# Causal grouped-query attention and sparsemax-routed LoRA feed-forward, each with residual layernorm

A Trainium2 kernel in Tile, and a series of changes to it. Each change is traced through the code, then its result is given.

The kernel walks 64 units, one per key-value group, batch and 128-row query tile: `unit_a` forms scores and softmax, `unit_b` multiplies by V one step later, and `unit_c` adds the output projection into `acc` two steps later. Float32 attention operands are divided by a power of two from `scales` and split into F16 `hi` and `lo` halves, so that three matmuls stand for one; group 0 instead starts from unscaled F32R halves and takes its scales in `CK`. Projections for the next group are traced between units, and weight loading and splitting run as generators in `jobs`, the first of which each `advance` call resumes by one step. PSUM is divided among the tags `pj`, `S`, `PV` and `wo`, and Tile orders engines and slot reuse from the traced accesses. Finished rows of the last group enter the `ffn` generators, which normalise, route, apply the feed-forward matmuls and store.

## The reference

~~~python
import numpy as np
import jax
import jax.numpy as jnp
def _softmax(x, axis=-1):
    return jax.nn.softmax(x, axis=axis)
def _gelu(x):
    return jax.nn.gelu(x, approximate=True)
def _silu(x):
    return jax.nn.silu(x)
def _sigmoid(x):
    return jax.nn.sigmoid(x)
def _layernorm(x, axis=-1, eps=1e-05):
    m = jnp.mean(x, axis=axis, keepdims=True)
    v = jnp.var(x, axis=axis, keepdims=True)
    return (x - m) / jnp.sqrt(v + eps)
def _scatter_add(tgt, idx, src, axis=0):
    return tgt.at[idx].add(src)
def _segment_sum(src, seg, n):
    return jax.ops.segment_sum(src, seg, n)
kernel_name = 'mk_seq_postln_d1_jaxref_r8_14a54f'
def setup_inputs(seed: int=0):
    np.random.seed(seed)
    _w = jnp.asarray
    def _L0_attn_setup():
        import jax, jax.numpy as jnp
        import numpy as np
        HIDDEN = 512
        NUM_HEADS = 32
        NUM_KV_HEADS = 8
        HEAD_DIM = 128
        key = jax.random.key(seed)
        k0, k1, k2, k3, k4 = jax.random.split(key, 5)
        B, S = (1, 256)
        s = 0.02
        return {'hidden_states': jax.random.normal(k0, (B, S, HIDDEN), dtype=jnp.float32), 'Wq': jax.random.normal(k1, (HIDDEN, NUM_HEADS * HEAD_DIM), dtype=jnp.float32) * s, 'Wk': jax.random.normal(k2, (HIDDEN, NUM_KV_HEADS * HEAD_DIM), dtype=jnp.float32) * s, 'Wv': jax.random.normal(k3, (HIDDEN, NUM_KV_HEADS * HEAD_DIM), dtype=jnp.float32) * s, 'Wo': jax.random.normal(k4, (NUM_HEADS * HEAD_DIM, HIDDEN), dtype=jnp.float32) * s}
    _L0_attn_in = _L0_attn_setup()
    def _L0_ffn_setup():
        import jax, jax.numpy as jnp
        import numpy as np
        def sparsemax(z):
            E = z.shape[-1]
            z_sorted = -jnp.sort(-z, axis=-1)
            z_cum = jnp.cumsum(z_sorted, axis=-1)
            k = jnp.arange(1, E + 1, dtype=z.dtype)
            support = 1.0 + k * z_sorted > z_cum
            k_z = jnp.sum(support, axis=-1, keepdims=True)
            tau_sum = jnp.take_along_axis(z_cum, k_z.astype(jnp.int32) - 1, axis=-1)
            tau = (tau_sum - 1.0) / k_z.astype(z.dtype)
            return jnp.maximum(z - tau, 0.0)
        key = jax.random.key(seed)
        ks = jax.random.split(key, 6)
        B, S, D_IN, D_OUT, E, R = (8, 256, 512, 512, 8, 16)
        x = jax.random.normal(ks[0], (B, S, D_IN), dtype=jnp.float32)
        W_base = jax.random.normal(ks[1], (D_OUT, D_IN), dtype=jnp.float32) * D_IN ** (-0.5)
        b_base = jax.random.normal(ks[2], (D_OUT,), dtype=jnp.float32) * 0.01
        W_router = jax.random.normal(ks[3], (E, D_IN), dtype=jnp.float32) * D_IN ** (-0.5)
        b_router = jnp.zeros((E,), dtype=jnp.float32)
        lora_A = jax.random.normal(ks[4], (E, D_IN, R), dtype=jnp.float32) * D_IN ** (-0.5)
        lora_B = jnp.zeros((E, R, D_OUT), dtype=jnp.float32)
        return {'x': x, 'W_base': W_base, 'b_base': b_base, 'W_router': W_router, 'b_router': b_router, 'lora_A': lora_A, 'lora_B': lora_B}
    _L0_ffn_in = _L0_ffn_setup()
    _d = {'L0_attn_hidden_states': _L0_attn_in['hidden_states'], 'L0_attn_Wq': _L0_attn_in['Wq'], 'L0_attn_Wk': _L0_attn_in['Wk'], 'L0_attn_Wv': _L0_attn_in['Wv'], 'L0_attn_Wo': _L0_attn_in['Wo'], 'L0_ffn_W_base': _L0_ffn_in['W_base'], 'L0_ffn_b_base': _L0_ffn_in['b_base'], 'L0_ffn_W_router': _L0_ffn_in['W_router'], 'L0_ffn_b_router': _L0_ffn_in['b_router'], 'L0_ffn_lora_A': _L0_ffn_in['lora_A'], 'L0_ffn_lora_B': _L0_ffn_in['lora_B']}
    _x0 = _d['L0_attn_hidden_states']
    _d['L0_attn_hidden_states'] = jax.random.normal(jax.random.fold_in(jax.random.key(seed), 1), (2, 512, 512), dtype=_x0.dtype)
    del _x0
    return _d
def reference(L0_attn_hidden_states, L0_attn_Wq, L0_attn_Wk, L0_attn_Wv, L0_attn_Wo, L0_ffn_W_base, L0_ffn_b_base, L0_ffn_W_router, L0_ffn_b_router, L0_ffn_lora_A, L0_ffn_lora_B):
    def _L0_attn_ref(hidden_states, Wq, Wk, Wv, Wo):
        import jax, jax.numpy as jnp
        import numpy as np
        HIDDEN = 512
        NUM_HEADS = 32
        NUM_KV_HEADS = 8
        HEAD_DIM = 128
        B, S, _ = hidden_states.shape
        n_rep = NUM_HEADS // NUM_KV_HEADS
        q = (hidden_states @ Wq).reshape(B, S, NUM_HEADS, HEAD_DIM).transpose(0, 2, 1, 3)
        k = (hidden_states @ Wk).reshape(B, S, NUM_KV_HEADS, HEAD_DIM).transpose(0, 2, 1, 3)
        v = (hidden_states @ Wv).reshape(B, S, NUM_KV_HEADS, HEAD_DIM).transpose(0, 2, 1, 3)
        k = jnp.repeat(k, n_rep, axis=1)
        v = jnp.repeat(v, n_rep, axis=1)
        scale = HEAD_DIM ** (-0.5)
        scores = jnp.einsum('bhqd,bhkd->bhqk', q, k) * scale
        causal = jnp.tril(jnp.ones((S, S), dtype=bool))
        scores = jnp.where(causal[None, None], scores, jnp.float32(-jnp.inf))
        probs = jax.nn.softmax(scores, axis=-1)
        out = jnp.einsum('bhqk,bhkd->bhqd', probs, v)
        out = out.transpose(0, 2, 1, 3).reshape(B, S, NUM_HEADS * HEAD_DIM)
        return out @ Wo
    def _L0_ffn_ref(x, W_base, b_base, W_router, b_router, lora_A, lora_B):
        import jax, jax.numpy as jnp
        import numpy as np
        def sparsemax(z):
            E = z.shape[-1]
            z_sorted = -jnp.sort(-z, axis=-1)
            z_cum = jnp.cumsum(z_sorted, axis=-1)
            k = jnp.arange(1, E + 1, dtype=z.dtype)
            support = 1.0 + k * z_sorted > z_cum
            k_z = jnp.sum(support, axis=-1, keepdims=True)
            tau_sum = jnp.take_along_axis(z_cum, k_z.astype(jnp.int32) - 1, axis=-1)
            tau = (tau_sum - 1.0) / k_z.astype(z.dtype)
            return jnp.maximum(z - tau, 0.0)
        base_out = jnp.einsum('bsd,od->bso', x, W_base) + b_base
        logits = jnp.einsum('bsd,ed->bse', x, W_router) + b_router
        weights = sparsemax(logits)
        h = jnp.einsum('bsd,edr->bser', x, lora_A)
        expert_out = jnp.einsum('bser,bse,ero->bso', h, weights, lora_B)
        return base_out + expert_out
    x = L0_attn_hidden_states
    x = _layernorm(x + _L0_attn_ref(x, L0_attn_Wq, L0_attn_Wk, L0_attn_Wv, L0_attn_Wo), axis=-1)
    x = _layernorm(x + _L0_ffn_ref(x, L0_ffn_W_base, L0_ffn_b_base, L0_ffn_W_router, L0_ffn_b_router, L0_ffn_lora_A, L0_ffn_lora_B), axis=-1)
    return x
_drawn_inputs = setup_inputs
def setup_inputs(seed=0):
    import zlib
    import numpy as np
    out = dict(_drawn_inputs(seed))
    spreads = {'L0_ffn_b_router': (0.0, 0.525), 'L0_ffn_lora_B': (0.0, 0.1)}
    factors = {'L0_attn_Wq': 4.558, 'L0_attn_Wk': 4.49, 'L0_ffn_b_base': 8.0}
    for name, (base, spread) in spreads.items():
        noise = np.random.default_rng([zlib.crc32(name.encode()), seed]).standard_normal(out[name].shape)
        drawn = base * np.exp(spread * noise) if base else spread * noise
        out[name] = jnp.asarray(drawn.astype(out[name].dtype))
    for name, factor in factors.items():
        out[name] = (out[name] * factor).astype(out[name].dtype)
    return out
~~~

## The kernel

This version passes the check below.

~~~python
from contextlib import ExitStack, nullcontext
import concourse.bass as bass
import concourse.tile as tile
from concourse import mybir
from concourse.masks import make_identity
from concourse._compat import with_exitstack
F32 = mybir.dt.float32
F32R = mybir.dt.float32r
F16 = mybir.dt.float16
I32 = mybir.dt.int32
BF16 = mybir.dt.bfloat16
AF = mybir.ActivationFunctionType
ALU = mybir.AluOpType
AX = mybir.AxisListType
P = 128
NB, S, HID = 2, 512, 512
NT = S // P
KC = HID // P
NG = 8
HPG = 4
NE, NR = 8, 16
NL = NE * NR + NE
NRAW = 10
NQ = 6
SCALE = float(P) ** -0.5
NEG = -1.0e30
BIG = 3.0e38
EPS = 1e-5
TOP = 15
CUT = 2.0**-18
@with_exitstack
def kernel_body(
    ctx: ExitStack,
    tc: tile.TileContext,
    x: bass.AP,
    xt: bass.AP,
    wq: bass.AP,
    wk: bass.AP,
    wv: bass.AP,
    wo: bass.AP,
    w_base: bass.AP,
    lar_in: bass.AP,
    bias_in: bass.AP,
    lora_b: bass.AP,
    out: bass.AP,
):
    nc = tc.nc
    const = ctx.enter_context(tc.tile_pool(name="const", bufs=1))
    sb = ctx.enter_context(tc.tile_pool(name="sb", bufs=1))
    ps = ctx.enter_context(tc.tile_pool(name="ps", bufs=1, space=bass.MemoryType.PSUM))
    x_rows = x.rearrange("b (t p) d -> (b t) p d", p=P)
    out_rows = out.rearrange("b (t p) d -> (b t) p d", p=P)
    warm = const.tile([P, S], BF16, tag="warm", name="warm")
    nc.vector.memset(warm, 0.0)
    wps = ps.tile([P, S], F32, tag="PV", name="wps", bufs=1)
    for j in range(6):
        nc.tensor.matmul(wps, warm[:, :P], warm, start=True, stop=True)
    ident = const.tile([P, P], F32, tag="ident", name="ident")
    make_identity(nc, ident)
    mask = const.tile([P, S], F32, tag="mask", name="mask")
    nc.gpsimd.memset(mask, 0.0)
    nc.gpsimd.affine_select(
        out=mask[:, S - P : S], in_=mask[:, S - P : S], pattern=[[-1, P]],
        compare_op=ALU.is_ge, fill=NEG, base=0, channel_multiplier=1,
    )
    cmh = const.tile([P, 1], F32, tag="cmh", name="cmh")
    nc.gpsimd.memset(cmh, -0.5)
    ones = const.tile([P, P], F32, tag="ones", name="ones")
    nc.gpsimd.memset(ones, 1.0)
    acc = {}
    def f(ap):
        return ap.bitcast(F32)
    hist = []
    def sync_load(dst, src):
        with tc.issue_after(hist[-2]) if len(hist) > 1 else nullcontext():
            return nc.sync.dma_start(dst, src)
    def sync_transpose(dst, src):
        hist.append(nc.sync.dma_start_transpose(dst, src).ins)
    def load_raw(src, name):
        raw = sb.tile([P, 512], F32, tag="raw", name=f"raw_{name}", bufs=NRAW)
        sync_load(raw, src if len(src.shape) == 2 else src.rearrange("p a c -> p (a c)"))
        return raw
    def split(hi, lo, view):
        nc.gpsimd.tensor_scalar(hi, view, 1.0, 1.0, ALU.mult, ALU.mult)
        nc.gpsimd.tensor_tensor(lo, view, f(hi), ALU.subtract)
    def split16(hi, lo, view, by, fast=False):
        if fast:
            nc.scalar.activation(hi, view, AF.Copy, scale=by)
        nc.gpsimd.tensor_scalar(view, view, by, 1.0, ALU.mult, ALU.mult)
        if not fast:
            nc.gpsimd.tensor_scalar(hi, view, 1.0, 1.0, ALU.mult, ALU.mult)
        nc.gpsimd.tensor_tensor(lo, view, hi, ALU.subtract)
    def amax(dst, view):
        nc.vector.tensor_reduce(dst, view, AX.X, ALU.max, apply_absolute_value=True)
    def scales(sc, mx, n, name, tag="pj"):
        sq = sb.tile([P, 8], F32, tag="sq", name=f"sq{name}", bufs=2)
        nc.vector.tensor_tensor(sq[:, :n], mx, mx, ALU.mult)
        tot = ps.tile([P, 8], F32, tag=tag, name=f"tot{name}", bufs=4 if tag == "S" else 2)
        mm = nc.tensor.matmul(tot[:, :n], ones, sq[:, :n], start=True, stop=True)
        nc.vector.tensor_scalar(
            sc[:, 1, :n].bitcast(I32), tot[:, :n].bitcast(I32), 24, 23,
            ALU.logical_shift_right, ALU.logical_shift_left,
        )
        nc.vector.tensor_scalar(sc[:, 0, :n], sc[:, 1, :n], 2.0**-109, 2.0 ** (64 - TOP), ALU.max, ALU.mult)
        last = nc.vector.reciprocal(sc[:, 1, :n], sc[:, 0, :n])
        return mm.ins, last.ins
    W, SC = {}, {}
    def source(g, j):
        if j < 4:
            return wq[g * HPG + j]
        if j < 6:
            return (wk, wv)[j - 4][g]
        r0 = (g * HPG + j - 6) * P
        return wo[r0 : r0 + P, :]
    def w_tile(g, j):
        shape = [P, 2, KC, P] if j < 6 else [P, 2, HID]
        tag, bufs = ("w", 12) if j < 6 else ("wo", 8)
        W[(g, j)] = sb.tile(shape, F16, tag=tag, name=f"w{g}_{j}", bufs=bufs)
        return [W[(g, j)][:, q].rearrange("p a c -> p (a c)") if j < 6 else W[(g, j)][:, q] for q in range(2)]
    def prepare(g, js):
        raws = [load_raw(source(g, j), f"{g}_{j}") for j in js]
        yield
        name = f"{g}_{js[0]}"
        rows = js[0] >= 6
        mx = sb.tile([P, 8], F32, tag="mx", name=f"mx{name}", bufs=2)
        for k, (j, raw) in enumerate(zip(js, raws)):
            j = k + 1 if rows else j
            amax(mx[:, j : j + 1], raw)
            if k % 2:
                yield
        sc = sb.tile([P, 2, 8], F32, tag="sc", name=f"sc{name}", bufs=8)
        if rows:
            amax(mx[:, 0:1], mx[:, 1:5])
        scales(sc, mx[:, : 1 if rows else 6], 1 if rows else 6, name)
        SC[(g, rows)] = sc
        yield
        for k, (j, raw) in enumerate(zip(js, raws)):
            j = 0 if rows else j
            split16(*w_tile(g, js[k]), raw, sc[:, 1, j : j + 1], g == 0)
            if k % 2:
                yield
    def run(gen):
        for _ in gen:
            pass
    xT, XS, CK = {}, {}, {}
    def load_xT(b, tag, bufs):
        raws = []
        for c in range(KC):
            raw = sb.tile([P, S], F32, tag=tag, name=f"xraw{b}_{c}_{tag}", bufs=bufs)
            if b == 0 and tag == "acc" and c % 2:
                nc.scalar.dma_start(raw, xt[b, :, c, :])
            else:
                sync_load(raw, xt[b, :, c, :])
            raws.append(raw)
        return raws
    def halves(tags, name, shape):
        return [sb.tile(shape, F32R, tag=t, name=f"{name}{q}", bufs=n) for q, (t, n) in enumerate(tags)]
    def split32(hi, lo, view, engine):
        nc.scalar.copy(hi, view)
        return engine.tensor_tensor(lo, view, f(hi), ALU.subtract).ins
    def x_factors(b, sc, col):
        xs = sb.tile([P, 4], F32, tag=f"xs{b}", name=f"xs{b}")
        t = sc[:, 0, col : col + 1]
        nc.vector.tensor_scalar(xs[:, 0:1], t, t, -SCALE / CUT**2, ALU.mult, ALU.mult)
        nc.vector.tensor_scalar(xs[:, 1:2], t, 1 / CUT, None, ALU.mult)
        XS[b] = (xs[:, 0:1], xs[:, 1:2], sc[:, 1, col : col + 1])
        ck = sb.tile([P, 8], F32, tag=f"ck{b}", name=f"ck{b}")
        nc.vector.tensor_scalar(
            ck[:, :6], SC[(0, False)][:, 1, :6], sc[:, 1, col : col + 1], CUT, ALU.mult, ALU.mult
        )
        CK[b] = ck
    def convert_x(b):
        raws = load_xT(b, "raw", NRAW)
        yield
        xT[b] = sb.tile([P, 2, KC, S], F16, tag=f"xT{b}", name=f"xT{b}")
        for c in range(KC):
            split16(xT[b][:, 0, c, :], xT[b][:, 1, c, :], raws[c], XS[b][2], True)
            if c % 2:
                yield
    def load_x(b):
        for t in range(b * NT, b * NT + NT):
            acc[t] = sb.tile([P, HID], F32, tag="acc", name=f"acc{t}", bufs=8)
            sync_load(acc[t], x_rows[t])
    def mm3(dst, pairs, first=True, last=True):
        n = len(pairs)
        for j, (a, b) in enumerate(pairs):
            nc.tensor.matmul(dst, a, b, start=first and j == 0, stop=last and j == n - 1)
    def cut_psum(hi, lo, psrc, by):
        nc.scalar.activation(hi, psrc, AF.Copy, scale=by)
        return nc.vector.scalar_tensor_tensor(lo, psrc, by, hi, ALU.mult, ALU.subtract).ins
    KT, QT, VT, LM = {}, {}, {}, {}
    WR, XR = {}, {}
    def project(dst, g, b, j):
        pairs = []
        for c in range(KC):
            if g:
                w2, x2 = W[(g, j)], xT[b]
                wh, wl, xh, xl = w2[:, 0, c, :], w2[:, 1, c, :], x2[:, 0, c, :], x2[:, 1, c, :]
            else:
                wh, wl, xh, xl = (a[:, c, :] for a in (*WR[j], *XR[b]))
            pairs += [(wh, xh), (wh, xl), (wl, xh)]
        mm3(dst, pairs)
    def cut(b, g, j):
        return CUT if g else CK[b][:, j : j + 1]
    def factors(g, b):
        lm = sb.tile([P, 8], F32, tag="lm", name=f"lm{g}_{b}", bufs=3)
        sc = SC[(g, False)]
        nc.vector.tensor_scalar(lm[:, 4:5], sc[:, 0, 4:5], XS[b][0], None, ALU.mult)
        nc.vector.tensor_scalar(lm[:, 0:4], sc[:, 0, 0:4], lm[:, 4:5], -(2.0**-80), ALU.mult, ALU.min)
        LM[(g, b)] = lm
    def pj(name, tag="pj"):
        return ps.tile([P, S], F32, tag=tag, name=name, bufs={"pj": 2, "S": 4}.get(tag, 1))
    def mul_k(g, b, tag="pj"):
        pk = pj(f"pk{g}_{b}", tag)
        project(pk, g, b, 4)
        return pk
    def end_k(g, b, pk):
        k2 = sb.tile([P, 2, S], F16, tag="K", name=f"k{g}_{b}", bufs=2)
        cut_psum(k2[:, 0, :], k2[:, 1, :], pk, cut(b, g, 4))
        KT[(g, b)] = k2
    def mul_q(g, b, h, tag="pj"):
        pq = pj(f"pq{g}_{b}_{h}", tag)
        project(pq, g, b, h)
        return pq
    def end_q(g, b, h, pq):
        q2 = sb.tile([P, 2, S], F16, tag="Q", name=f"q{g}_{b}_{h}", bufs=NQ)
        QT[(g, b, h)] = q2
        return cut_psum(q2[:, 0, :], q2[:, 1, :], pq, cut(b, g, h))
    def mul_v(g, b, tag="pj"):
        pv = pj(f"pvp{g}_{b}", tag)
        project(pv, g, b, 5)
        return pv
    def end_v(g, b, pv):
        v2 = sb.tile([P, 2, S], F16, tag="V2", name=f"v2{g}_{b}")
        cut_psum(v2[:, 0, :], v2[:, 1, :], pv, cut(b, g, 5))
        vt = sb.tile([P, 2 * NT, P], F16, tag="VT", name=f"vt{g}_{b}", bufs=2)
        sync_transpose(vt, v2.rearrange("p a s -> p (a s)"))
        VT[(g, b)] = vt
    def proj(g, b, j):
        if j == 4:
            factors(g, b)
            end_k(g, b, mul_k(g, b))
        elif j == 5:
            end_v(g, b, mul_v(g, b))
        else:
            end_q(g, b, j, mul_q(g, b, j))
    PT = {}
    def unit_a(g, b, i):
        n = P * (i + 1)
        k2, lm = KT[(g, b)], LM[(g, b)]
        phl = sb.tile([P, 2, HPG, n], F16, tag="PHL", name=f"phl{g}_{b}_{i}", bufs=2)
        es = []
        st = sb.tile([P, 4, HPG], F32, tag="ast", name=f"ast{g}_{b}_{i}", bufs=3)
        for h in range(HPG):
            q2 = QT[(g, b, h)]
            sc = ps.tile([P, S], F32, tag="S", name=f"s{g}_{b}_{i}_{h}", bufs=4)
            qs = slice(i * P, (i + 1) * P)
            mm3(sc[:, :n], [
                (q2[:, 0, qs], k2[:, 0, :n]),
                (q2[:, 0, qs], k2[:, 1, :n]),
                (q2[:, 1, qs], k2[:, 0, :n]),
            ])
            nc.vector.tensor_tensor_reduce(
                out=sc[:, :n], in0=sc[:, :n], in1=mask[:, S - n :], scale=lm[:, h : h + 1], scalar=BIG,
                op0=ALU.add, op1=ALU.min, accum_out=st[:, 0, h : h + 1],
            )
            nc.scalar.activation(
                sc[:, :n], sc[:, :n], AF.Exp, bias=st[:, 0, h : h + 1], scale=-1.0, accum_out=st[:, 1, h : h + 1]
            )
            es.append(sc)
            if h % 2 == 0:
                continue
            nc.vector.reciprocal(st[:, 2, h - 1 : h + 1], st[:, 1, h - 1 : h + 1])
            rec = st[:, 2, h - 1 : h + 1]
            nc.vector.scalar_tensor_tensor(st[:, 3, h - 1 : h + 1], rec, 32768.0, rec, ALU.mult, ALU.max)
            for j in (h - 1, h):
                cut_psum(phl[:, 0, j, :], phl[:, 1, j, :], es[j][:, :n], st[:, 3, j : j + 1])
        pt = sb.tile([P, 2, HPG, i + 1, P], F16, tag="PT", name=f"pt{g}_{b}_{i}", bufs=2)
        sync_transpose(
            pt.rearrange("p a h t q -> p (a h t) q"), phl.rearrange("p a h n -> p (a h n)")
        )
        PT[(g, b, i)] = pt
    OT = {}
    def unit_b(g, b, i):
        vt = VT[(g, b)]
        pt = PT.pop((g, b, i))
        pv = ps.tile([P, HPG, P], F32, tag="PV", name=f"pv{g}_{b}_{i}")
        pairs = []
        for kt in range(i + 1):
            vh, vl = vt[:, kt, :], vt[:, NT + kt, :]
            pairs += [(vh, pt[:, 0, :, kt, :]), (vh, pt[:, 1, :, kt, :]), (vl, pt[:, 0, :, kt, :])]
        mm3(pv, pairs)
        o2 = sb.tile([P, 2, HPG, P], F16, tag="O", name=f"o{g}_{b}_{i}", bufs=2)
        cut_psum(o2[:, 0], o2[:, 1], pv, 2.0**-15)
        OT[(g, b, i)] = o2
    def out_factor(g, b):
        lm = LM[(g, b)]
        nc.vector.tensor_scalar(
            lm[:, 7:8], SC[(g, False)][:, 0, 5:6], XS[b][1], SC[(g, True)][:, 0, 0:1], ALU.mult, ALU.mult
        )
    def unit_c(g, b, i, first):
        o2 = OT.pop((g, b, i))
        if first:
            out_factor(g, b)
        pw = ps.tile([P, HID], F32, tag="wo", name=f"pw{g}_{b}_{i}", bufs=1)
        pairs = []
        for h in range(HPG):
            w2 = W[(g, 6 + h)]
            pairs += [(o2[:, 0, h, :], w2[:, 0, :]), (o2[:, 0, h, :], w2[:, 1, :]), (o2[:, 1, h, :], w2[:, 0, :])]
        mm3(pw, pairs)
        a = acc[b * NT + i]
        nc.vector.scalar_tensor_tensor(a, pw, LM[(g, b)][:, 7:8], a, ALU.mult, ALU.add)
    F = {}
    def ffn_setup():
        base = [sb.tile([P, KC, HID], F32R, tag=f"base{q}", name=f"base{q}") for q in range(2)]
        for c in range(KC):
            split(base[0][:, c, :], base[1][:, c, :], load_raw(w_base[:, c, :], f"base{c}"))
            yield
        lar = sb.tile([P, KC, NL], F32, tag="lar", name="lar")
        sync_load(lar, lar_in)
        F["base"], F["lar"] = base, lar
        lb = sb.tile([P, 2, HID], F32R, tag="lorab", name="lorab")
        split(lb[:, 0, :], lb[:, 1, :], load_raw(lora_b, "lorab"))
        F["lb"] = lb
        bias = sb.tile([P, HID + NE], F32, tag="ffnbias", name="ffnbias")
        sync_load(bias, bias_in.broadcast_to([P, HID + NE]))
        F["bias"] = bias
        kk = sb.tile([P, NE], F32, tag="karr", name="karr")
        for e in range(NE):
            nc.gpsimd.memset(kk[:, e : e + 1], float(e + 1))
        F["k"] = kk
    def behind(engine):
        return tc.issue_after(next(i for i in reversed(nc.cur_bb.bb.instructions) if i.engine == engine))
    def layernorm(dst, src, name, tail):
        st = sb.tile([P, 12], F32, tag="lnst", name=f"ln{name}", bufs=2)
        nc.vector.bn_stats(st[:, 0:6], src)
        nc.vector.bn_aggr(st[:, 6:8], st[:, 0:6])
        nc.vector.tensor_scalar(st[:, 9:10], st[:, 7:8], EPS, None, ALU.add)
        with tc.high_priority():
            nc.gpsimd.tensor_tensor(st[:, 8:9], st[:, 9:10], cmh, ALU.pow)
        yield
        with nullcontext() if tail else behind(mybir.EngineType.DVE):
            nc.vector.tensor_scalar(dst, src, st[:, 6:7], st[:, 8:9], ALU.subtract, ALU.mult)
    def ffn(t, tail):
        base, lar, lb, bias, kk = F["base"], F["lar"], F["lb"], F["bias"], F["k"]
        a = acc[t]
        yield from layernorm(a, a, f"a{t}", tail)
        px = ps.tile([P, KC, P], F32, tag="S" if tail else "wo", name=f"px{t}", bufs=4 if tail else 1)
        for c in range(KC):
            nc.tensor.transpose(px[:, c, :], a[:, c * P : (c + 1) * P], ident)
        xf = sb.tile([P, KC, P], F32, tag="xf", name=f"xf{t}")
        x2 = sb.tile([P, 2, KC, P], F32R, tag="x2", name=f"x2{t}")
        nc.scalar.copy(xf, px)
        nc.scalar.copy(x2[:, 0], px)
        nc.vector.tensor_tensor(x2[:, 1], px, f(x2[:, 0]), ALU.subtract)
        nc.gpsimd.tensor_tensor(a, a, bias[:, :HID], ALU.add)
        yield
        pb = ps.tile([P, NL], F32, tag="S" if tail else "pj", name=f"pb{t}", bufs=4 if tail else 2)
        mm3(pb, [(xf[:, c, :], lar[:, c, :]) for c in range(KC)])
        def base_part():
            pa = ps.tile([P, HID], F32, tag="pj", name=f"pa{t}", bufs=2)
            pairs = []
            for c in range(KC):
                xh, xl = x2[:, 0, c, :], x2[:, 1, c, :]
                pairs += [(xh, base[0][:, c, :]), (xh, base[1][:, c, :]), (xl, base[0][:, c, :])]
            mm3(pa, pairs, last=False)
            return pa
        if tail:
            pa = base_part()
        r = sb.tile([P, 6, NE], F32, tag="rt", name=f"rt{t}", bufs=2)
        s = sb.tile([P, 4], F32, tag="rs", name=f"rs{t}", bufs=2)
        z, zs, zc, sup, tmp, w = (r[:, j, :] for j in range(6))
        nc.vector.tensor_tensor(z, pb[:, NE * NR :], bias[:, HID:], ALU.add)
        nc.vector.max(zs, z)
        nc.vector.tensor_tensor_scan(zc, zs, zs, 0.0, ALU.add, ALU.bypass)
        nc.vector.tensor_tensor(tmp, zs, kk, ALU.mult)
        nc.vector.scalar_tensor_tensor(sup, tmp, 1.0, zc, ALU.add, ALU.is_gt, accum_out=s[:, 0:1])
        nc.vector.scalar_tensor_tensor(tmp, kk, s[:, 0:1], zc, ALU.is_equal, ALU.mult, accum_out=s[:, 1:2])
        nc.vector.reciprocal(s[:, 3:4], s[:, 0:1])
        nc.vector.tensor_scalar(s[:, 2:3], s[:, 1:2], -1.0, s[:, 3:4], ALU.add, ALU.mult)
        nc.vector.tensor_scalar(w, z, s[:, 2:3], 0.0, ALU.subtract, ALU.max)
        hw = sb.tile([P, NE, NR], F32, tag="hw", name=f"hw{t}")
        nc.vector.tensor_tensor(
            hw, pb[:, : NE * NR].rearrange("p (e r) -> p e r", e=NE),
            w.unsqueeze(2).broadcast_to([P, NE, NR]), ALU.mult,
        )
        yield
        ph = ps.tile([P, P], F32, tag="S" if tail else "wo", name=f"phw{t}", bufs=4 if tail else 1)
        nc.tensor.transpose(ph, hw.rearrange("p e r -> p (e r)"), ident)
        h2 = sb.tile([P, 2, P], F32R, tag="h2", name=f"h2{t}")
        nc.scalar.copy(h2[:, 0, :], ph)
        nc.vector.tensor_tensor(h2[:, 1, :], ph, f(h2[:, 0, :]), ALU.subtract)
        yield
        if not tail:
            pa = base_part()
        mm3(pa, [(h2[:, 0, :], lb[:, 0, :]), (h2[:, 0, :], lb[:, 1, :]), (h2[:, 1, :], lb[:, 0, :])], first=False)
        nc.vector.tensor_tensor(a, a, pa, ALU.add)
        y = sb.tile([P, HID], F32, tag="y", name=f"y{t}", bufs=2)
        yield from layernorm(y, a, f"b{t}", tail)
        nc.sync.dma_start(out_rows[t], y)
        yield
    live = []
    def step_ffn(one=False):
        for gen in live[:1] if one else live[::-1]:
            if next(gen, "end") == "end":
                live.remove(gen)
    groups = [(g, b) for g in range(NG - 2) for b in range(NB)]
    groups += [(g, b) for b in range(NB) for g in (NG - 2, NG - 1)]
    starts = {g: groups.index((g, 0)) for g in range(NG)}
    units = [(g, b, i if (g, b) != groups[-1] else NT - 1 - i) for g, b in groups for i in range(NT)]
    JS = (4, 0, 1, 5, 2, 3)
    x0 = load_xT(0, "acc", 8)
    w0 = {}
    for j in JS:
        w0[j] = load_raw(source(0, j), f"0_{j}")
    x1 = load_xT(1, "acc", 8)
    XR[0] = halves((("base0", 1), ("base1", 1)), "xr0", [P, KC, S])
    XR[1] = halves((("xr0", 1), ("xr1", 1)), "xr1", [P, KC, S])
    def split_w0(j, engine):
        WR[j] = halves((("w", 12), ("w", 12)), f"wr{j}_", [P, KC, P])
        return split32(*(a.rearrange("p a c -> p (a c)") for a in WR[j]), w0[j], engine)
    parked = {}
    def start_w0(j, tag, engine):
        lo = split_w0(j, engine)
        parked[j] = (mul_k if j == 4 else mul_v)(0, 0, tag) if j > 3 else mul_q(0, 0, j, tag)
        return lo
    mx = sb.tile([P, 16], F32, tag="mx0", name="mx0")
    split_w0(4, nc.gpsimd)
    for c in range(KC):
        lo = split32(*(a[:, c, :] for a in XR[0]), x0[c], nc.vector)
    parked[4] = mul_k(0, 0, "pj")
    lo = start_w0(0, "pj", nc.vector)
    start_w0(1, "PV", nc.gpsimd)
    with tc.issue_after(lo):
        for c in range(KC):
            amax(mx[:, 8 + c : 9 + c], x0[c])
        amax(mx[:, 6:7], mx[:, 8:12])
        for j in JS[:3]:
            amax(mx[:, j : j + 1], w0[j])
    lo = start_w0(5, "wo", nc.vector)
    start_w0(2, "S", nc.gpsimd)
    with tc.issue_after(lo):
        for j in JS[3:]:
            amax(mx[:, j : j + 1], w0[j])
    SC[(0, False)] = sc = sb.tile([P, 2, 8], F32, tag="sc0", name="sc0")
    tot, last = scales(sc, mx[:, :7], 7, "0", "S")
    with tc.issue_after(tot):
        start_w0(3, "S", nc.gpsimd)
    x_factors(0, sc, 6)
    factors(0, 0)
    end_k(0, 0, parked[4])
    end_q(0, 0, 0, parked[0])
    end_q(0, 0, 1, parked[1])
    end_v(0, 0, parked[5])
    end_q(0, 0, 2, parked[2])
    cuts = end_q(0, 0, 3, parked[3])
    for c in range(KC):
        split32(*(a[:, c, :] for a in XR[1]), x1[c], nc.gpsimd)
        with tc.issue_after(cuts):
            amax(mx[:, 12 + c : 13 + c], x1[c])
    amax(mx[:, 7:8], mx[:, 12:16])
    sc1 = sb.tile([P, 2, 8], F32, tag="sc1", name="sc1")
    scales(sc1, mx[:, 7:8], 1, "1")
    x_factors(1, sc1, 0)
    load_x(0)
    with tc.issue_after(cuts):
        run(prepare(0, (6, 7, 8, 9)))
    def step_live():
        step_ffn(s < len(units) - NT + LC)
    jobs = []
    def advance():
        for gen in jobs[:1]:
            if next(gen, "end") == "end":
                jobs.remove(gen)
    LB, LC = 1, 2
    for s in range(len(units) + LC):
        if s < len(units):
            g, b, i = units[s]
            k = s // NT
            nx = groups[k + 1] if k + 1 < len(groups) else None
            if s == 1:
                jobs += [convert_x(0), prepare(1, JS), convert_x(1)]
            if s == NT:
                load_x(1)
            if i == 0 and (g, b) != groups[-1]:
                for g2 in range(1, NG):
                    if g2 > 1 and starts[g2] == k + 2:
                        jobs.append(prepare(g2, JS))
                    if starts[g2] == k + 1:
                        jobs.append(prepare(g2, (6, 7, 8, 9)))
                if k == 8:
                    jobs.append(ffn_setup())
            advance()
            unit_a(g, b, i)
            step_live()
            if nx:
                for j in ((4, 0), (1,), (5,), (2, 3))[i]:
                    proj(*nx, j)
                    advance()
            step_live()
        if s >= LB and s - LB < len(units):
            unit_b(*units[s - LB])
            step_live()
            advance()
        if s >= LC:
            n = s - LC
            u = units[n]
            unit_c(*u, n % NT == 0)
            advance()
            step_live()
            if u == (NG - 1, 1, NT - 1):
                while live:
                    step_ffn(True)
            if u[0] == NG - 1:
                live.append(ffn(u[1] * NT + u[2], u[1] == NB - 1))
    while live:
        step_ffn()
_OUTS = [((2, 512, 512), "float32")]
def _layout(inputs):
    import numpy as np
    a = {k.split("_", 2)[2]: np.asarray(v) for k, v in inputs.items()}
    def blocks(w):
        return w.reshape(KC, P, -1, P).transpose(2, 1, 0, 3)
    def rows(w):
        return w.reshape(KC, P, -1).transpose(1, 0, 2)
    x = a["hidden_states"]
    lar = np.concatenate([a["lora_A"].transpose(1, 0, 2).reshape(HID, NE * NR), a["W_router"].T], axis=1)
    out = {
        "x": x,
        "xt": x.transpose(0, 2, 1).reshape(NB, KC, P, S).transpose(0, 2, 1, 3),
        "wq": blocks(a["Wq"]),
        "wk": blocks(a["Wk"]),
        "wv": blocks(a["Wv"]),
        "wo": a["Wo"],
        "base": rows(a["W_base"].T),
        "lar": rows(lar),
        "bias": np.concatenate([a["b_base"], a["b_router"]])[None, :],
        "lora_b": a["lora_B"].reshape(NE * NR, HID),
    }
    return {k: np.ascontiguousarray(v) for k, v in out.items()}
def kernel(**inputs):
    import numpy as _np
    import concourse.bacc as _bacc
    import concourse.tile as _tile
    from concourse import mybir as _mybir
    from concourse.bass_utils import run_bass_kernel_spmd as _run
    nc = _bacc.Bacc("TRN2", target_bir_lowering=False, num_devices=1)
    arrays, args = {}, []
    for name, a in _layout(inputs).items():
        arrays[f"in_{name}_dram"] = a
        args.append(nc.dram_tensor(f"in_{name}_dram", a.shape, _mybir.dt.from_np(a.dtype), kind="ExternalInput").ap())
    for i, (shape, dtype) in enumerate(_OUTS):
        dt = _mybir.dt.from_np(_np.dtype(dtype))
        args.append(nc.dram_tensor(f"out_{i}_dram", shape, dt, kind="ExternalOutput").ap())
    with _tile.TileContext(nc) as tc:
        kernel_body(tc, *args)
    r = _run(nc, [arrays], core_ids=[0])
    got = tuple(r.results[0][f"out_{i}_dram"] for i in range(len(_OUTS)))
    return got[0]
~~~

## The check

Each version is built for the chip and then run in the instruction-level simulator with its race detector on. The run must end, and the outputs must be finite and agree with the reference within bounds. A version can fail by a data race (a PSUM bank conflict among them), a semaphore race, a deadlock, NaN or inf, wrong values, a read of memory that it has not written, or a refusal by the build. The simulator fills memory that was never written with NaN and refuses most reads of bytes that still belong to an earlier tile. Tile gives a tile its slot at its first write; tiles of one tag take their slots in the order in which the code first writes them, while other ready work may be reordered; a deadlock over slots is found when the kernel is built.

## Change 1, to the kernel above

~~~diff
--- before.py
+++ after.py
@@ -92,18 +92,18 @@
         nc.gpsimd.tensor_tensor(lo, view, hi, ALU.subtract)
     def amax(dst, view):
         nc.vector.tensor_reduce(dst, view, AX.X, ALU.max, apply_absolute_value=True)
-    def scales(sc, mx, n, name, tag="pj"):
+    def scales(sc, mx, n, name):
         sq = sb.tile([P, 8], F32, tag="sq", name=f"sq{name}", bufs=2)
         nc.vector.tensor_tensor(sq[:, :n], mx, mx, ALU.mult)
-        tot = ps.tile([P, 8], F32, tag=tag, name=f"tot{name}", bufs=4 if tag == "S" else 2)
-        mm = nc.tensor.matmul(tot[:, :n], ones, sq[:, :n], start=True, stop=True)
+        tot = ps.tile([P, 8], F32, tag="pj", name=f"tot{name}", bufs=2)
+        nc.tensor.matmul(tot[:, :n], ones, sq[:, :n], start=True, stop=True)
         nc.vector.tensor_scalar(
             sc[:, 1, :n].bitcast(I32), tot[:, :n].bitcast(I32), 24, 23,
             ALU.logical_shift_right, ALU.logical_shift_left,
         )
         nc.vector.tensor_scalar(sc[:, 0, :n], sc[:, 1, :n], 2.0**-109, 2.0 ** (64 - TOP), ALU.max, ALU.mult)
-        last = nc.vector.reciprocal(sc[:, 1, :n], sc[:, 0, :n])
-        return mm.ins, last.ins
+        nc.vector.reciprocal(sc[:, 1, :n], sc[:, 0, :n])
+        return sc
     W, SC = {}, {}
     def source(g, j):
         if j < 4:
@@ -157,7 +157,7 @@
         return [sb.tile(shape, F32R, tag=t, name=f"{name}{q}", bufs=n) for q, (t, n) in enumerate(tags)]
     def split32(hi, lo, view, engine):
         nc.scalar.copy(hi, view)
-        return engine.tensor_tensor(lo, view, f(hi), ALU.subtract).ins
+        engine.tensor_tensor(lo, view, f(hi), ALU.subtract)
     def x_factors(b, sc, col):
         xs = sb.tile([P, 4], F32, tag=f"xs{b}", name=f"xs{b}")
         t = sc[:, 0, col : col + 1]
@@ -187,7 +187,7 @@
             nc.tensor.matmul(dst, a, b, start=first and j == 0, stop=last and j == n - 1)
     def cut_psum(hi, lo, psrc, by):
         nc.scalar.activation(hi, psrc, AF.Copy, scale=by)
-        return nc.vector.scalar_tensor_tensor(lo, psrc, by, hi, ALU.mult, ALU.subtract).ins
+        nc.vector.scalar_tensor_tensor(lo, psrc, by, hi, ALU.mult, ALU.subtract)
     KT, QT, VT, LM = {}, {}, {}, {}
     WR, XR = {}, {}
     def project(dst, g, b, j):
@@ -224,8 +224,8 @@
         return pq
     def end_q(g, b, h, pq):
         q2 = sb.tile([P, 2, S], F16, tag="Q", name=f"q{g}_{b}_{h}", bufs=NQ)
+        cut_psum(q2[:, 0, :], q2[:, 1, :], pq, cut(b, g, h))
         QT[(g, b, h)] = q2
-        return cut_psum(q2[:, 0, :], q2[:, 1, :], pq, cut(b, g, h))
     def mul_v(g, b, tag="pj"):
         pv = pj(f"pvp{g}_{b}", tag)
         project(pv, g, b, 5)
@@ -418,34 +418,25 @@
     XR[1] = halves((("xr0", 1), ("xr1", 1)), "xr1", [P, KC, S])
     def split_w0(j, engine):
         WR[j] = halves((("w", 12), ("w", 12)), f"wr{j}_", [P, KC, P])
-        return split32(*(a.rearrange("p a c -> p (a c)") for a in WR[j]), w0[j], engine)
+        split32(*(a.rearrange("p a c -> p (a c)") for a in WR[j]), w0[j], engine)
     parked = {}
-    def start_w0(j, tag, engine):
-        lo = split_w0(j, engine)
-        parked[j] = (mul_k if j == 4 else mul_v)(0, 0, tag) if j > 3 else mul_q(0, 0, j, tag)
-        return lo
-    mx = sb.tile([P, 16], F32, tag="mx0", name="mx0")
     split_w0(4, nc.gpsimd)
     for c in range(KC):
-        lo = split32(*(a[:, c, :] for a in XR[0]), x0[c], nc.vector)
+        split32(*(a[:, c, :] for a in XR[0]), x0[c], nc.vector)
     parked[4] = mul_k(0, 0, "pj")
-    lo = start_w0(0, "pj", nc.vector)
-    start_w0(1, "PV", nc.gpsimd)
-    with tc.issue_after(lo):
-        for c in range(KC):
-            amax(mx[:, 8 + c : 9 + c], x0[c])
-        amax(mx[:, 6:7], mx[:, 8:12])
-        for j in JS[:3]:
-            amax(mx[:, j : j + 1], w0[j])
-    lo = start_w0(5, "wo", nc.vector)
-    start_w0(2, "S", nc.gpsimd)
-    with tc.issue_after(lo):
-        for j in JS[3:]:
-            amax(mx[:, j : j + 1], w0[j])
-    SC[(0, False)] = sc = sb.tile([P, 2, 8], F32, tag="sc0", name="sc0")
-    tot, last = scales(sc, mx[:, :7], 7, "0", "S")
-    with tc.issue_after(tot):
-        start_w0(3, "S", nc.gpsimd)
+    for j, tag, engine in (
+        (0, "pj", nc.vector), (1, "PV", nc.gpsimd), (5, "wo", nc.vector), (2, "S", nc.gpsimd), (3, "S", nc.gpsimd)
+    ):
+        split_w0(j, engine)
+        parked[j] = mul_v(0, 0, tag) if j == 5 else mul_q(0, 0, j, tag)
+    mx = sb.tile([P, 16], F32, tag="mx0", name="mx0")
+    for c in range(KC):
+        amax(mx[:, 8 + c : 9 + c], x0[c])
+    amax(mx[:, 6:7], mx[:, 8:12])
+    for j in JS:
+        amax(mx[:, j : j + 1], w0[j])
+    sc = sb.tile([P, 2, 8], F32, tag="sc0", name="sc0")
+    SC[(0, False)] = scales(sc, mx[:, :7], 7, "0")
     x_factors(0, sc, 6)
     factors(0, 0)
     end_k(0, 0, parked[4])
@@ -453,18 +444,15 @@
     end_q(0, 0, 1, parked[1])
     end_v(0, 0, parked[5])
     end_q(0, 0, 2, parked[2])
-    cuts = end_q(0, 0, 3, parked[3])
+    end_q(0, 0, 3, parked[3])
     for c in range(KC):
-        split32(*(a[:, c, :] for a in XR[1]), x1[c], nc.gpsimd)
-        with tc.issue_after(cuts):
-            amax(mx[:, 12 + c : 13 + c], x1[c])
+        split32(*(a[:, c, :] for a in XR[1]), x1[c], nc.vector if c % 2 else nc.gpsimd)
+        amax(mx[:, 12 + c : 13 + c], x1[c])
     amax(mx[:, 7:8], mx[:, 12:16])
     sc1 = sb.tile([P, 2, 8], F32, tag="sc1", name="sc1")
-    scales(sc1, mx[:, 7:8], 1, "1")
-    x_factors(1, sc1, 0)
+    x_factors(1, scales(sc1, mx[:, 7:8], 1, "1"), 0)
     load_x(0)
-    with tc.issue_after(cuts):
-        run(prepare(0, (6, 7, 8, 9)))
+    run(prepare(0, (6, 7, 8, 9)))
     def step_live():
         step_ffn(s < len(units) - NT + LC)
     jobs = []
@@ -478,13 +466,13 @@
             g, b, i = units[s]
             k = s // NT
             nx = groups[k + 1] if k + 1 < len(groups) else None
-            if s == 1:
-                jobs += [convert_x(0), prepare(1, JS), convert_x(1)]
+            if s == 0:
+                jobs += [convert_x(0), convert_x(1)]
             if s == NT:
                 load_x(1)
             if i == 0 and (g, b) != groups[-1]:
                 for g2 in range(1, NG):
-                    if g2 > 1 and starts[g2] == k + 2:
+                    if starts[g2] == k + 2:
                         jobs.append(prepare(g2, JS))
                     if starts[g2] == k + 1:
                         jobs.append(prepare(g2, (6, 7, 8, 9)))
~~~

The change drops the `issue_after` ordering around start-up, moves `tot` from PSUM tag `S` to `pj`, splits `x1` on two engines, and queues `convert_x` for both batches at `s == 0`, ahead of `prepare(1, JS)`. Two things are to be checked: whether `tot` can get a `pj` slot while `parked[4]` and `parked[0]` await their scales, and whether `W[(1, j)]` and `xT[b]` are written before `project` reads them.

`parked[4] = mul_k(0, 0, "pj")` and the loop entry `(0, "pj", nc.vector)` write `pk0_0` and `pq0_0_0`, which take both slots of PSUM tag `pj`. `tot0` is the third `pj` tile in write order. The two products are read only by `end_k(0, 0, parked[4])` and `end_q(0, 0, 0, parked[0])`, whose `cut` for group 0 is a column of `CK[0]`. `x_factors` computes `CK[0]` from `sc[:, 1]`, and `scales` computes that from `tot`.

So `tot0` waits for a slot, the slot waits for `CK[0]`, and `CK[0]` waits for `tot0`. Behind this, `sq0` stays held for its matmul, `sq1` fills the second `sq` slot, and `prepare(0, (6, 7, 8, 9))` needs a third.

`convert_x(0)` and `convert_x(1)` take 4 `advance` calls each, and `prepare(1, JS)` finishes its splits in its eighth. Units 0 to 3 make 3, 3, 4 and 5 calls, and unit 4 makes the sixteenth ahead of `proj` for group 1. That place holds, but the `pj` circle cannot be scheduled.

Verdict: it deadlocks.

Result: the version deadlocked.

~~~text
DeadlockException: Deadlock detected!
Tile sq0_6_326 (needed by I-327, InstTensorTensor from kernel.py::97) is waiting for a slot of tag 'sq' of pool 'sb' (bufs=2); all of that tag's slots are held by sq0_242, sq1_291.
Tile tot0_244 (needed by I-245, InstMatmult from kernel.py::99) is waiting for a slot of tag 'pj' of pool 'ps' (bufs=2); all of that tag's slots are held by pk0_0_131, pq0_0_0_148.
If the tiles on a line above must be live at the same time, raise bufs= for their tag or give some of them another tag.
  line 543, in kernel: with _tile.TileContext(nc) as tc:
~~~

## Change 2, to the kernel above

~~~diff
--- before.py
+++ after.py
@@ -484,7 +484,7 @@
                 load_x(1)
             if i == 0 and (g, b) != groups[-1]:
                 for g2 in range(1, NG):
-                    if g2 > 1 and starts[g2] == k + 2:
+                    if starts[g2] == k + 2:
                         jobs.append(prepare(g2, JS))
                     if starts[g2] == k + 1:
                         jobs.append(prepare(g2, (6, 7, 8, 9)))
~~~

The change drops the `g2 > 1` condition, so the loop also queues `prepare(1, JS)` at the first unit, beside the one queued at `s == 1`. Two things are to be checked: whether the `w`, `raw` and `sc` slots suffice for both runs without a circular wait, and whether `project` and `factors` find matching `W[(1, j)]`, `SC[(1, False)]` and `xT[b]` already written when they are traced.

`advance` resumes only `jobs[:1]`, so the order is `prepare(1, JS)`, `convert_x(0)`, `prepare(1, JS)`, `convert_x(1)`, taking 9, 4, 9 and 4 calls. Group 0's `WR` fills all 12 `w` slots. The first run writes its six tiles in calls 6 to 8, after `proj` of columns 4, 0 and 1 for `(0, 1)` has read six `WR` tiles. The second writes six in calls 19 to 21, after unit 3 has read the rest. One generator holds at most 6 of 10 `raw` slots, and four `sc` tiles are opened through unit 7, in 8 slots. Every slot wait looks back to earlier code, so no circle forms.

Units 0 to 3 make 15 calls, and call 16 precedes `proj(1, 0, 4)`. `SC[(1, False)]` exists at call 5, every `W[(1, j)]` at call 8 and all of `xT[0]` at call 12. Calls 18 to 21 rebind `SC` and `W`, but both runs read the same `source(1, j)`, so scales and halves are equal and mixing them is exact. `xT[1]` is finished at call 25, in unit 6; unit 8 reads it first.

Verdict: it passes the check.

Result: the version passed the check.

## Change 3, on top of change 2

~~~diff
--- before.py
+++ after.py
@@ -478,8 +478,8 @@
             g, b, i = units[s]
             k = s // NT
             nx = groups[k + 1] if k + 1 < len(groups) else None
-            if s == 1:
-                jobs += [convert_x(0), prepare(1, JS), convert_x(1)]
+            if s == 0:
+                jobs += [convert_x(0), convert_x(1)]
             if s == NT:
                 load_x(1)
             if i == 0 and (g, b) != groups[-1]:
~~~

The change queues `convert_x(0)` and `convert_x(1)` at `s == 0` and removes the `prepare(1, JS)` queued between them at `s == 1`, leaving the one queued by the loop. Two things are to be checked: whether the `advance` calls finish each `W[(1, j)]` and `SC[(1, False)]` before `proj` for group 1 uses them, and whether the `raw` and `w` slots are freed in the new job order.

At `s == 0` the list becomes `convert_x(0)`, `convert_x(1)`, and then the loop appends `prepare(1, JS)`, since `starts[1]` is 2 and `k` is 0. The converters use calls 1 to 4 and 5 to 8. `prepare` loads in call 9, takes maxima in 10 to 12, sets `SC[(1, False)]` in 13 and splits column pairs (4, 0), (1, 5) and (2, 3) in 14, 15 and 16. Units 0 to 3 make 3 + 3 + 4 + 5 = 15 calls, and unit 4 makes call 16 before `proj(1, 0, 4)`. Its `factors` and every later `project` for group 1 find their tiles written, `xT[0]` since call 3 and `xT[1]` since call 7.

The `raw` tag has 10 slots, and start-up code reads all ten of its own tiles before the loop. The converters open four in calls 1 and 5 and finish them in calls 3 and 7; `prepare` opens six in call 9. No more than six are open. Call 14 stands in unit 3 after `proj(0, 1, 3)`, the last reader of `WR`, so all 12 `w` slots can be released for six new tiles.

Verdict: it passes the check.

Result: the version passed the check.

## Change 4, to the kernel above

~~~diff
--- before.py
+++ after.py
@@ -26,8 +26,8 @@
 NEG = -1.0e30
 BIG = 3.0e38
 EPS = 1e-5
-TOP = 15
-CUT = 2.0**-18
+TOP = 14
+CUT = 2.0**-24
 @with_exitstack
 def kernel_body(
     ctx: ExitStack,
~~~

The change lowers `TOP` from 15 to 14 and `CUT` from 2^-18 to 2^-24, which shrinks the scaled operands and the F16 halves cut from PSUM. Two things are to be checked: whether the `hi` and `lo` halves written by `split16` and `cut_psum` keep enough precision in F16, and whether `x_factors`, `factors` and `out_factor` undo exactly the scaling that `scales` and `cut` apply.

`scales` halves the exponent of a sum of squares, giving a power of two that is less than a factor √2 below any maximum. With `TOP` 14, `split16` outputs stay under √2·2^14, about 23,170, against F16's 65,504. A projection adds 512 products under 2^29 each, so PSUM stays under 2^38 and `CUT` brings it under 2^14. For the drawn inputs, x is scaled by about 2^9 and `wq` by about 2^12, so a query of spread 2.06 is cut to about 0.26. There `hi` steps by 2^-12 and `lo` resolves down to F16's 2^-24, so the pair carries about 22 bits.

`cut` applies `CUT` once to each of K, Q and V, through `CK[b]` in group 0. `x_factors` holds `-SCALE / CUT**2` for the K and Q pair and `1 / CUT` for V; the powers of two in them are now 2^48 and 2^24, both exact. `TOP` enters only `sc[:, 0]`, and `sc[:, 1]` is its reciprocal; `factors` and `out_factor` multiply by the matching `sc[:, 0]` columns. Both constants cancel in every unit.

Verdict: it passes the check.

Result: the version passed the check.

## Change 5, on top of change 3

~~~diff
--- before.py
+++ after.py
@@ -1,7 +1,7 @@
 from contextlib import ExitStack, nullcontext
 import concourse.bass as bass
 import concourse.tile as tile
-from concourse import mybir
+from concourse import bass_isa, mybir
 from concourse.masks import make_identity
 from concourse._compat import with_exitstack
 F32 = mybir.dt.float32
@@ -65,8 +65,6 @@
     )
     cmh = const.tile([P, 1], F32, tag="cmh", name="cmh")
     nc.gpsimd.memset(cmh, -0.5)
-    ones = const.tile([P, P], F32, tag="ones", name="ones")
-    nc.gpsimd.memset(ones, 1.0)
     acc = {}
     def f(ap):
         return ap.bitcast(F32)
@@ -92,18 +90,15 @@
         nc.gpsimd.tensor_tensor(lo, view, hi, ALU.subtract)
     def amax(dst, view):
         nc.vector.tensor_reduce(dst, view, AX.X, ALU.max, apply_absolute_value=True)
-    def scales(sc, mx, n, name, tag="pj"):
-        sq = sb.tile([P, 8], F32, tag="sq", name=f"sq{name}", bufs=2)
-        nc.vector.tensor_tensor(sq[:, :n], mx, mx, ALU.mult)
-        tot = ps.tile([P, 8], F32, tag=tag, name=f"tot{name}", bufs=4 if tag == "S" else 2)
-        mm = nc.tensor.matmul(tot[:, :n], ones, sq[:, :n], start=True, stop=True)
+    def scales(sc, mx, n, name):
+        al = sb.tile([P, 8], F32, tag="al", name=f"al{name}", bufs=2)
+        nc.gpsimd.partition_all_reduce(al[:, :n], mx, P, bass_isa.ReduceOp.max)
         nc.vector.tensor_scalar(
-            sc[:, 1, :n].bitcast(I32), tot[:, :n].bitcast(I32), 24, 23,
-            ALU.logical_shift_right, ALU.logical_shift_left,
+            sc[:, 1, :n].bitcast(I32), al[:, :n].bitcast(I32), 0x7F800000, None, ALU.bitwise_and
         )
-        nc.vector.tensor_scalar(sc[:, 0, :n], sc[:, 1, :n], 2.0**-109, 2.0 ** (64 - TOP), ALU.max, ALU.mult)
-        last = nc.vector.reciprocal(sc[:, 1, :n], sc[:, 0, :n])
-        return mm.ins, last.ins
+        nc.vector.tensor_scalar(sc[:, 0, :n], sc[:, 1, :n], 2.0**-46, 2.0**-TOP, ALU.max, ALU.mult)
+        nc.vector.reciprocal(sc[:, 1, :n], sc[:, 0, :n])
+        return sc
     W, SC = {}, {}
     def source(g, j):
         if j < 4:
@@ -157,12 +152,12 @@
         return [sb.tile(shape, F32R, tag=t, name=f"{name}{q}", bufs=n) for q, (t, n) in enumerate(tags)]
     def split32(hi, lo, view, engine):
         nc.scalar.copy(hi, view)
-        return engine.tensor_tensor(lo, view, f(hi), ALU.subtract).ins
+        engine.tensor_tensor(lo, view, f(hi), ALU.subtract)
     def x_factors(b, sc, col):
         xs = sb.tile([P, 4], F32, tag=f"xs{b}", name=f"xs{b}")
         t = sc[:, 0, col : col + 1]
-        nc.vector.tensor_scalar(xs[:, 0:1], t, t, -SCALE / CUT**2, ALU.mult, ALU.mult)
-        nc.vector.tensor_scalar(xs[:, 1:2], t, 1 / CUT, None, ALU.mult)
+        nc.vector.tensor_scalar(xs[:, 0:1], t, t, -SCALE * 2.0**48, ALU.mult, ALU.mult)
+        nc.vector.tensor_scalar(xs[:, 1:2], t, 2.0**24, None, ALU.mult)
         XS[b] = (xs[:, 0:1], xs[:, 1:2], sc[:, 1, col : col + 1])
         ck = sb.tile([P, 8], F32, tag=f"ck{b}", name=f"ck{b}")
         nc.vector.tensor_scalar(
@@ -187,7 +182,7 @@
             nc.tensor.matmul(dst, a, b, start=first and j == 0, stop=last and j == n - 1)
     def cut_psum(hi, lo, psrc, by):
         nc.scalar.activation(hi, psrc, AF.Copy, scale=by)
-        return nc.vector.scalar_tensor_tensor(lo, psrc, by, hi, ALU.mult, ALU.subtract).ins
+        nc.vector.scalar_tensor_tensor(lo, psrc, by, hi, ALU.mult, ALU.subtract)
     KT, QT, VT, LM = {}, {}, {}, {}
     WR, XR = {}, {}
     def project(dst, g, b, j):
@@ -224,8 +219,8 @@
         return pq
     def end_q(g, b, h, pq):
         q2 = sb.tile([P, 2, S], F16, tag="Q", name=f"q{g}_{b}_{h}", bufs=NQ)
+        cut_psum(q2[:, 0, :], q2[:, 1, :], pq, cut(b, g, h))
         QT[(g, b, h)] = q2
-        return cut_psum(q2[:, 0, :], q2[:, 1, :], pq, cut(b, g, h))
     def mul_v(g, b, tag="pj"):
         pv = pj(f"pvp{g}_{b}", tag)
         project(pv, g, b, 5)
@@ -418,34 +413,25 @@
     XR[1] = halves((("xr0", 1), ("xr1", 1)), "xr1", [P, KC, S])
     def split_w0(j, engine):
         WR[j] = halves((("w", 12), ("w", 12)), f"wr{j}_", [P, KC, P])
-        return split32(*(a.rearrange("p a c -> p (a c)") for a in WR[j]), w0[j], engine)
+        split32(*(a.rearrange("p a c -> p (a c)") for a in WR[j]), w0[j], engine)
     parked = {}
-    def start_w0(j, tag, engine):
-        lo = split_w0(j, engine)
-        parked[j] = (mul_k if j == 4 else mul_v)(0, 0, tag) if j > 3 else mul_q(0, 0, j, tag)
-        return lo
-    mx = sb.tile([P, 16], F32, tag="mx0", name="mx0")
     split_w0(4, nc.gpsimd)
     for c in range(KC):
-        lo = split32(*(a[:, c, :] for a in XR[0]), x0[c], nc.vector)
+        split32(*(a[:, c, :] for a in XR[0]), x0[c], nc.vector)
     parked[4] = mul_k(0, 0, "pj")
-    lo = start_w0(0, "pj", nc.vector)
-    start_w0(1, "PV", nc.gpsimd)
-    with tc.issue_after(lo):
-        for c in range(KC):
-            amax(mx[:, 8 + c : 9 + c], x0[c])
-        amax(mx[:, 6:7], mx[:, 8:12])
-        for j in JS[:3]:
-            amax(mx[:, j : j + 1], w0[j])
-    lo = start_w0(5, "wo", nc.vector)
-    start_w0(2, "S", nc.gpsimd)
-    with tc.issue_after(lo):
-        for j in JS[3:]:
-            amax(mx[:, j : j + 1], w0[j])
-    SC[(0, False)] = sc = sb.tile([P, 2, 8], F32, tag="sc0", name="sc0")
-    tot, last = scales(sc, mx[:, :7], 7, "0", "S")
-    with tc.issue_after(tot):
-        start_w0(3, "S", nc.gpsimd)
+    for j, tag, engine in (
+        (0, "pj", nc.vector), (1, "PV", nc.gpsimd), (5, "wo", nc.vector), (2, "S", nc.gpsimd), (3, "S", nc.gpsimd)
+    ):
+        split_w0(j, engine)
+        parked[j] = mul_v(0, 0, tag) if j == 5 else mul_q(0, 0, j, tag)
+    mx = sb.tile([P, 16], F32, tag="mx0", name="mx0")
+    for c in range(KC):
+        amax(mx[:, 8 + c : 9 + c], x0[c])
+    amax(mx[:, 6:7], mx[:, 8:12])
+    for j in JS:
+        amax(mx[:, j : j + 1], w0[j])
+    sc = sb.tile([P, 2, 8], F32, tag="sc0", name="sc0")
+    SC[(0, False)] = scales(sc, mx[:, :7], 7, "0")
     x_factors(0, sc, 6)
     factors(0, 0)
     end_k(0, 0, parked[4])
@@ -453,18 +439,15 @@
     end_q(0, 0, 1, parked[1])
     end_v(0, 0, parked[5])
     end_q(0, 0, 2, parked[2])
-    cuts = end_q(0, 0, 3, parked[3])
+    end_q(0, 0, 3, parked[3])
     for c in range(KC):
-        split32(*(a[:, c, :] for a in XR[1]), x1[c], nc.gpsimd)
-        with tc.issue_after(cuts):
-            amax(mx[:, 12 + c : 13 + c], x1[c])
+        split32(*(a[:, c, :] for a in XR[1]), x1[c], nc.vector if c % 2 else nc.gpsimd)
+        amax(mx[:, 12 + c : 13 + c], x1[c])
     amax(mx[:, 7:8], mx[:, 12:16])
     sc1 = sb.tile([P, 2, 8], F32, tag="sc1", name="sc1")
-    scales(sc1, mx[:, 7:8], 1, "1")
-    x_factors(1, sc1, 0)
+    x_factors(1, scales(sc1, mx[:, 7:8], 1, "1"), 0)
     load_x(0)
-    with tc.issue_after(cuts):
-        run(prepare(0, (6, 7, 8, 9)))
+    run(prepare(0, (6, 7, 8, 9)))
     def step_live():
         step_ffn(s < len(units) - NT + LC)
     jobs = []
~~~

The change computes `scales` from a `partition_all_reduce` maximum masked to its exponent instead of a matmul of squares, writes literal powers of two into `x_factors`, and removes the start-up `issue_after` ordering. Two things are to be checked: whether the `2.0**48` and `2.0**24` factors cancel the `CUT` that `cut` applies, and whether operands scaled by `sc[:, 1]` at this `TOP` stay finite in F16.

`CUT` is still `2.0**-18`. `cut` returns it for groups 1 to 7, and `CK[b]` includes it for group 0, so each of K, Q and V carries one factor 2^-18. A score is a K and Q product and carries 2^-36, but `x_factors` now multiplies by `-SCALE * 2.0**48`. `factors` passes this into `lm[:, 0:4]`, and 2^12 = 4096 is left over. V carries 2^-18 while `xs[:, 1:2]` multiplies by `2.0**24`, so `out_factor` leaves 2^6 = 64.

In `unit_a` a key only 0.03 below its row's maximum becomes exp(-123), which is zero in float32, so softmax rows collapse towards a single key. `unit_c` then adds 64 times that result to `acc`, and the layernorm cannot restore the lost residual share.

The masked exponent in `scales` puts operands below 2·2^15 = 65,536, while F16 rounds 65,520 and above to infinity. That is a second weakness, needing a maximum within 1/4096 of the next power of two. The leftover factors need no special input: every group's scores and output are wrong.

Verdict: it gives wrong values.

Result: the version gave wrong values.

~~~text
output 0 (2, 512, 512): relative error 1.188e+00 (under 2e-2 is asked for); farthest at (0, 393, 393): -1.7046082019805908 for 13.402849197387695
~~~
